# A change to a kernel

A Trainium2 kernel in raw Bass. Each change is traced through the code before it is run; then its result is given, and at the end why.

## The inputs

From the reference program:

~~~python
kernel_name = 'mk_sandwich_d1_jaxref_r4_d1c13b'
_drawn_inputs = setup_inputs
def setup_inputs(seed: int=0):
    np.random.seed(seed)
    _w = jnp.asarray
    def _L0_attn_setup():
        import jax, jax.numpy as jnp
        import numpy as np
        EMBED_DIM = 512
        NUM_HEADS = 16
        HEAD_DIM = EMBED_DIM // NUM_HEADS
        WINDOW = 128
        THETA = 10000.0
        def _rope_cos_sin(seq_len, dim, dtype):
            inv_freq = 1.0 / THETA ** (jnp.arange(0, dim, 2, dtype=jnp.float32) / dim)
            t = jnp.arange(seq_len, dtype=jnp.float32)
            angles = t[:, None] * inv_freq[None, :]
            angles = jnp.repeat(angles, 2, axis=-1)
            return (jnp.cos(angles).astype(dtype), jnp.sin(angles).astype(dtype))
        def _rotate_half(x):
            x2 = x.reshape(*x.shape[:-1], x.shape[-1] // 2, 2)
            rot = jnp.stack([-x2[..., 1], x2[..., 0]], axis=-1)
            return rot.reshape(x.shape)
        key = jax.random.key(seed)
        k1, k2, k3, k4 = jax.random.split(key, 4)
        x = jax.random.normal(k1, (2, 512, EMBED_DIM), dtype=jnp.float32)
        scale = 1.0 / np.sqrt(EMBED_DIM)
        W_qkv = jax.random.normal(k2, (EMBED_DIM, 3 * EMBED_DIM), dtype=jnp.float32) * scale
        W_out = jax.random.normal(k3, (EMBED_DIM, EMBED_DIM), dtype=jnp.float32) * scale
        b_out = jax.random.normal(k4, (EMBED_DIM,), dtype=jnp.float32) * 0.01
        return {'x': x, 'W_qkv': W_qkv, 'W_out': W_out, 'b_out': b_out}
    _L0_attn_in = _L0_attn_setup()
    def _L0_ffn_setup():
        import jax, jax.numpy as jnp
        import numpy as np
        D_MODEL = 512
        D_EXPERT = 2048
        EPS = 1e-08
        def ternary_quant(w):
            scale = jnp.mean(jnp.abs(w)) + EPS
            q = jnp.clip(jnp.round(w / scale), -1.0, 1.0) * scale
            return w + jax.lax.stop_gradient(q - w)
        key = jax.random.key(seed)
        k_x, k_up, k_gate, k_down = jax.random.split(key, 4)
        std_in = 1.0 / np.sqrt(D_MODEL)
        std_exp = 1.0 / np.sqrt(D_EXPERT)
        return {'x': jax.random.normal(k_x, (4, 512, D_MODEL), dtype=jnp.float32), 'W_up': jax.random.normal(k_up, (D_EXPERT, D_MODEL), dtype=jnp.float32) * std_in, 'W_gate': jax.random.normal(k_gate, (D_EXPERT, D_MODEL), dtype=jnp.float32) * std_in, 'W_down': jax.random.normal(k_down, (D_MODEL, D_EXPERT), dtype=jnp.float32) * std_exp}
    _L0_ffn_in = _L0_ffn_setup()
    _d = {'L0_attn_x': _L0_attn_in['x'], 'L0_attn_W_qkv': _L0_attn_in['W_qkv'], 'L0_attn_W_out': _L0_attn_in['W_out'], 'L0_attn_b_out': _L0_attn_in['b_out'], 'L0_ffn_W_up': _L0_ffn_in['W_up'], 'L0_ffn_W_gate': _L0_ffn_in['W_gate'], 'L0_ffn_W_down': _L0_ffn_in['W_down']}
    _x0 = _d['L0_attn_x']
    _d['L0_attn_x'] = jax.random.normal(jax.random.fold_in(jax.random.key(seed), 1), (2, 2048, 512), dtype=_x0.dtype)
    del _x0
    return _d
def setup_inputs(seed=0):
    import zlib
    import numpy as np
    out = dict(_drawn_inputs(seed))
    spreads = {}
    factors = {}
    for name, (base, spread) in spreads.items():
        noise = np.random.default_rng([zlib.crc32(name.encode()), seed]).standard_normal(out[name].shape)
        drawn = base * np.exp(spread * noise) if base else spread * noise
        out[name] = jnp.asarray(drawn.astype(out[name].dtype))
    for name, factor in factors.items():
        out[name] = (out[name] * factor).astype(out[name].dtype)
    return out
~~~

## The kernel

This version passes the check below. Parts that the changes do not touch are left out, as marked.

~~~python
from contextlib import ExitStack
import numpy as np
import concourse.bass as bass
from concourse import mybir
P = 128
F32 = mybir.dt.float32
F16 = mybir.dt.float16
I32 = mybir.dt.int32
ALU = mybir.AluOpType
ACT = mybir.ActivationFunctionType
AX = mybir.AxisListType
D = 512
# ... lines 13 to 15 left out
F = 2048
BATCH, SEQ = 2, 2048
TOK = BATCH * SEQ
MT = 512
NM = TOK // MT
TT = MT // P
DC = D // P
# ... lines 23 to 81 left out
        self.jobs = []
# ... lines 83 to 92 left out
def jobs_before(plan, i):
    if plan is FIRST:
        return len(BEFORE)
    return len(BEFORE) + len(FIRST.jobs) - len(MIDDLE.jobs) + i * len(MIDDLE.jobs)
def bank_of(plan, n):
    return (len(BEFORE) + (0 if plan is FIRST else len(FIRST.jobs)) + n) % 2
def tile_of(job, i):
    return i - 1 if is_behind(job) else i + 1 if is_ahead(job) else i
def at_least(engine, semaphore, value):
    if isinstance(value, int) and value <= 0:
        return
    engine.wait_ge(semaphore, value)
def worked_out(engine, *values):
    return [v if isinstance(v, int) else engine.snap(engine.to_reg(v)) for v in values]
def settled(engine, semaphore):
    engine.wait_ge(semaphore, 1)
def layer(nc, x, w_qkv, w_out, b_out, w_up, w_gate, w_down, cos_t, sin_t, bands, ident_in, out):
    with ExitStack() as whole:
# ... lines 111 to 119 stand in the diff
        def ps(name):
# ... lines 121 to 127 stand in the diff
        sinT = sb("sinT", [P, MT])
        band = sb("band", [P, 2 * P])
        band0 = sb("band0", [P, 2 * P])
        xn = sb("xn", [P, TT, D])
        xnT = sb("xnT", [P, DC, MT])
# ... lines 133 to 137 left out
        mv_y = sb("mv_y", [P, TT, 2])
        var_y = sb("var_y", [P, TT])
        rstd_y = sb("rstd_y", [P, TT])
# ... lines 141 to 143 left out
        Qp = sb("Qp", [P, 2, 4, MT], F16)
        Kp = sb("Kp", [P, 2, 4, MT], F16)
        Kc = sb("Kc", [P, H, P], F16)
        vT = sb("vT", [P, MT])
        Vp = sb("Vp", [P, 2, TT, 4, 2 * HD], F16)
        Vc = sb("Vc", [P, H, 2 * HD], F16)
        prob = sb("prob", [P, 4, 2, 2 * P])
        peak = sb("peak", [P, 4, 2])
        rsum = sb("rsum", [P, 2, 4])
        rinv = sb("rinv", [P, 2, 4])
        p_hi = sb("p_hi", [P, 2, 4, P], F16)
        p_lo = sb("p_lo", [P, 2, 4, P], F16)
        o_raw = sb("o_raw", [P, 2, 4, HD])
# ... lines 157 to 164 stand in the diff
        S_ps = [ps("S0"), ps("S1")]
# ... lines 166 to 176 stand in the diff
        job_full = sem("job_full")
        cos_done, swap_done, vT_done, v_hi_done, v_lo_done = (
            sem("cos_done"), sem("swap_done"), sem("vT_done"), sem("v_hi_done"), sem("v_lo_done"))
        xnT_done, oT_done, y_copied = sem("xnT_done"), sem("oT_done"), sem("y_copied")
        sin_done, rot_done, r_hi_done, r_lo_done = sem("sin_done"), sem("rot_done"), sem("r_hi_done"), sem("r_lo_done")
        k_carried, v_carried = sem("k_carried"), sem("v_carried")
        x_stats, x_mv, x_var, x_rstd, xn_done = sem("x_stats"), sem("x_mv"), sem("x_var"), sem("x_rstd"), sem("xn_done")
        y_stats, y_mv, y_var, y_rstd = sem("y_stats"), sem("y_mv"), sem("y_var"), sem("y_rstd")
        z_done, x1_done = sem("z_done"), sem("x1_done")
        def emptied(engine, job, i):
            kind, idx = job
            i = tile_of(job, i)
            if kind in ("Q", "K"):
                at_least(engine, swap_done, 2 * (i * NG + idx) + (1 if kind == "Q" else 2))
            elif kind == "V":
                at_least(engine, vT_done, i * NG + idx + 1)
            elif kind == "VT":
                at_least(engine, v_lo_done, i * NG + idx + 1)
            elif kind == "OT":
                at_least(engine, oT_done, i * NG + idx + 1)
            elif kind == "T":
                at_least(engine, xnT_done, i * DC + idx + 1)
            elif kind == "Y":
                at_least(engine, y_copied, i * TT + idx + 1)
        block = ctx.enter_context(nc.Block())
        @block.sync
# ... lines 203 to 210 stand in the diff
            sp.dma_start(band0[:], bands[0]).then_inc(band0_in, 16)
            sp.dma_start(X[:, TT:2 * TT, :], x_tiles[:, TT:2 * TT, :]).then_inc(x1_in, 16)
            sp.dma_start(Wo[:], w_out.rearrange("(c p) n -> p c n", p=P)).then_inc(wo_in, 16)
            sp.dma_start(bias_bc[:], b_out.rearrange("(a n) -> a n", a=1).to_broadcast([P, D])).then_inc(bias_in, 16)
            sp.dma_start(X[:, 2 * TT:, :], x_tiles[:, 2 * TT:, :]).then_inc(x_rest_in, 16)
            def pack(i, g):
# ... lines 217 to 220 left out
                at_least(sp, q_packed, packed_before)
                sp.dma_start(spill[0].rearrange("s p t -> p s t"), split[:, 0]).then_inc(q_spilled, 16)
                sp.wait_ge(q_spilled, written)
                at_least(sp, score_done, scored)
                for row, part in enumerate((0, 0, 1, 1)):
                    sp.dma_start(Qp[row * HD:(row + 1) * HD, g % 2],
                                 spill[0, part].rearrange("(h d) t -> d h t", h=4)).then_inc(q_packed, 16)
                sp.wait_ge(r_lo_done, k_split)
                at_least(sp, k_packed, packed_before)
                sp.dma_start(spill[1].rearrange("s p t -> p s t"), split[:, 1]).then_inc(k_spilled, 16)
                sp.wait_ge(k_spilled, written)
                at_least(sp, k_carried, carried)
                for row, part in enumerate((0, 1, 0, 1)):
                    sp.dma_start(Kp[row * HD:(row + 1) * HD, g % 2],
                                 spill[1, part].rearrange("(h d) t -> d h t", h=4)).then_inc(k_packed, 16)
            def macro_tile(i, plan):
# ... lines 237 to 242 stand in the diff
                sp.wait_ge(cos_done, rotations)
                sp.wait_ge(sin_done, rotations)
                sp.dma_start(cosT[:], row(cos_t, next_tile)).then_inc(table_in, 16)
                sp.dma_start(sinT[:], row(sin_t, next_tile)).then_inc(table_in, 16)
                pack(i + 1, 0)
                sp.wait_ge(logit_done, used)
                sp.dma_start(band0[:], row(bands, next_tile)).then_inc(band0_in, 16)
                pack(i + 1, 1)
            def row(t, n):
# ... lines 252 to 259 left out
        def _(pool):
            pool.memset(minus_half[:], -0.5).then_inc(set_up, 1)
            pool.memset(Kc[:], 0.0).then_inc(set_up, 1)
            pool.memset(Vc[:], 0.0).then_inc(set_up, 1)
            pool.wait_ge(set_up, 3)
            def rstd_of_x(i):
# ... lines 266 to 268 left out
                pool.tensor_scalar(var_x[:], mv_x[:, :, 1], EPS, None, ALU.add).then_inc(x_var, 1)
                pool.wait_ge(x_var, i + 1)
                pool.tensor_tensor(rstd_x[:], var_x[:], minus_half[:], ALU.pow).then_inc(x_rstd, 1)
            def rstd_of_y(i, t):
# ... lines 273 to 276 left out
                pool.tensor_scalar(var_y[:, t:t + 1], mv_y[:, t, 1:2], EPS, None, ALU.add).then_inc(y_var, 1)
# ... lines 278 to 280 left out
            def rotate(i, g):
                n = 2 * (i * NG + g)
                def times_sin(a):
                    pool.wait_ge(swap_done, n + a + 1)
                    pool.tensor_tensor(swp[:, a, :], swp[:, a, :], sinT[:], ALU.mult).then_inc(sin_done, 1)
                def add(a):
                    pool.wait_ge(cos_done, n + a + 1)
                    pool.wait_ge(sin_done, n + a + 1)
                    pool.tensor_tensor(rot[:, a, :], rot[:, a, :], swp[:, a, :], ALU.add).then_inc(rot_done, 1)
                def low(a):
                    pool.wait_ge(r_hi_done, n + a + 1)
                    pool.tensor_tensor(split[:, a, 1], rot[:, a, :], split[:, a, 0], ALU.subtract).then_inc(r_lo_done, 1)
                times_sin(0)
                add(0)
                times_sin(1)
                low(0)
                add(1)
                low(1)
# ... lines 299 to 305 stand in the diff
                        rstd_of_x(i + 1)
                    if plan is not FIRST:
                        rstd_of_y(i - 1, g)
                    if g < 2:
                        rotate(i, g + 2)
                    elif plan is not LAST:
                        rotate(i + 1, g - 2)
                    if plan is not FIRST:
                        residual(i - 1, g)
            rstd_of_x(0)
            pool.wait_ge(wmax_done, 1)
            pool.partition_all_reduce(wmax_all[:], wmax[:], P, bass.bass_isa.ReduceOp.max).then_inc(wmax_spread, 1)
# ... lines 318 to 328 left out
        def _(act):
            def empty(job, i, number, bank):
                kind, g = job
                n = tile_of(job, i) * NG + g
                if kind == "V":
                    act.wait_ge(job_full, number + 1)
                    nc.scalar.activation(vT[:], J_ps[bank][:], ACT.Copy).then_inc(vT_done, 1)
                elif kind == "VT":
                    act.wait_ge(job_full, number + 1)
                    at_least(act, av_done, (n - 1) * STEPS)
                    at_least(act, v_carried, n - 1)
                    nc.scalar.activation(Vp[:, g % 2, :, :, 0:HD],
                                         J_ps[bank][:].rearrange("p (t h d) -> p t h d", t=TT, h=4),
                                         ACT.Copy).then_inc(v_hi_done, 1)
                elif kind == "OT":
                    act.wait_ge(job_full, number + 1)
# ... lines 345 to 351 stand in the diff
                n = tile_of(job, i) * NG + g
                act.wait_ge(rot_done, 2 * n + a + 1)
                at_least(act, (q_spilled, k_spilled)[a], 16 * n)
                nc.scalar.activation(split[:, a, 0], rot[:, a, :], ACT.Copy).then_inc(r_hi_done, 1)
            def exp(i, u):
                act.wait_ge(logit_done, i * UNITS + u + 1)
                if u % 2 == 0:
                    at_least(act, o_inv, i * (UNITS // 2) + u // 2 - 1)
                for h in range(2):
                    col = 2 * (u % 2) + h
                    e = nc.scalar.activation(prob[:, u % 4, h, :], prob[:, u % 4, h, :], ACT.Exp,
                                             bias=peak[:, u % 4, h:h + 1], scale=-1.0,
                                             accum_out=rsum[:, u // 2 % 2, col:col + 1])
                e.then_inc(exp_done, 1)
            def p_high(i, u):
                act.wait_ge(pt_done, i * UNITS + u + 1)
                at_least(act, av_done, i * UNITS + u - 1)
                nc.scalar.activation(p_hi[:, u % 2, :, :],
                                     PT_ps[u % 2][:].rearrange("p (a k) -> p a k", a=4),
                                     ACT.Copy, scale=P_SCALE).then_inc(p_hi_done, 1)
            def macro_tile(i, plan):
                for u in range(UNITS):
                    if u + 1 < UNITS or plan is not LAST:
                        exp(i, u + 1)
                    for job in plan.ends[u]:
                        n = plan.jobs.index(job)
                        empty(job, i, jobs_before(plan, i) + n, bank_of(plan, n))
                    if u >= 2:
                        rotations = [(job, i) for job in plan.ends[u - 2]]
                    else:
                        rotations = [(job, i - 1) for job in MIDDLE.ends[u - 2]] if plan is not FIRST else []
                    for job, of in rotations:
# ... lines 384 to 389 stand in the diff
                    rotated_high(("Q", 0), -1)
                    rotated_high(("K", 0), -1)
            rotated_high(("Q", 1), -1)
            rotated_high(("K", 1), -1)
            exp(0, 0)
            macro_tile(0, FIRST)
            with act.Fori(1, NM - 1) as i:
                macro_tile(i, MIDDLE)
            macro_tile(NM - 1, LAST)
            done = jobs_before(LAST, NM - 1) + len(LAST.jobs)
            empty(AFTER[0], NM, done, done % 2)
        @block.vector
        def _(dve):
# ... lines 403 to 411 left out
            def layer_norm(i, t):
                dve.wait_ge(x_rstd, i + 1)
                x_row = X[:, bass.ds(i * TT + t, 1), :]
                nc.vector.tensor_scalar(xn[:, t:t + 1, :], x_row, mv_x[:, t, 0:1], rstd_x[:, t:t + 1],
                                        ALU.subtract, ALU.mult).then_inc(xn_done, 1)
            def empty(job, i, number, bank):
# ... lines 418 to 420 left out
                if kind in ("Q", "K"):
                    a = 0 if kind == "Q" else 1
                    dve.wait_ge(job_full, number + 1)
                    dve.wait_ge(table_in, 32 * (tile + 1))
                    at_least(dve, r_lo_done, 2 * n + a - 1)
                    nc.vector.tensor_tensor(rot[:, a, :], J_ps[bank][:], cosT[:], ALU.mult).then_inc(cos_done, 1)
                    nc.vector.stream_shuffle(swp[:, a, :], J_ps[bank][:],
                                             [d ^ 1 for d in range(HD)]).then_inc(swap_done, 1)
                elif kind == "VT":
                    dve.wait_ge(v_hi_done, n + 1)
                    nc.vector.tensor_tensor(Vp[:, g % 2, :, :, HD:2 * HD],
                                            J_ps[bank][:].rearrange("p (t h d) -> p t h d", t=TT, h=4),
                                            Vp[:, g % 2, :, :, 0:HD], ALU.subtract).then_inc(v_lo_done, 1)
                elif kind == "Y":
                    dve.wait_ge(job_full, number + 1)
                    nc.vector.tensor_tensor(y_sb[:, g, :], J_ps[bank][:], bias_bc[:], ALU.add).then_inc(y_copied, 1)
# ... lines 437 to 451 left out
            def p_low(i, u):
                dve.wait_ge(p_hi_done, i * UNITS + u + 1)
                at_least(dve, av_done, i * UNITS + u - 1)
                nc.vector.scalar_tensor_tensor(p_lo[:, u % 2, :, :],
                                               PT_ps[u % 2][:].rearrange("p (a k) -> p a k", a=4), P_SCALE,
                                               p_hi[:, u % 2, :, :], ALU.mult, ALU.subtract).then_inc(p_lo_done, 1)
            def normalise(i, k, plan=None):
# ... lines 459 to 461 left out
                nc.vector.tensor_reduce(
                    o_raw[:, k % 2, :, :],
                    O_ps[k % 2][:, 0:4 * 2 * HD].rearrange("p (h s d) -> p h d s", h=4, s=2),
                    AX.X, ALU.add).then_inc(o_read, 1)
# ... lines 466 to 468 left out
                if t == 0 and plan is not FIRST:
                    before = jobs_before(plan, i)
                    dve.wait_ge(job_full, before + plan.jobs.index(("OT", 3)) + 1 if g == NG - 1 else before)
                nc.vector.scalar_tensor_tensor(
                    o_n[:, g, t, :, :], o_raw[:, k % 2, :, :], o_scale[:],
                    rinv[:, k % 2, :].unsqueeze(2).to_broadcast([P, 4, HD]), ALU.mult, ALU.mult).then_inc(o_norm, 1)
# ... lines 475 to 480 left out
            def y_statistics(i, t):
                dve.wait_ge(y_copied, i * TT + t + 1)
                nc.vector.bn_stats(st_y[:, t, :], y_sb[:, t, :]).then_inc(y_stats, 1)
            def y_moments(i, t):
                stats = worked_out(dve, i * TT + t + 1)[0]
                settled(dve, x0_in)
                dve.wait_ge(y_stats, stats)
# ... lines 488 to 494 stand in the diff
                    g, s = u // STEPS, u % STEPS
                    if u + 2 < UNITS or plan is not LAST:
                        logits(i, u + 2)
                    for job in plan.ends[u]:
                        n = plan.jobs.index(job)
                        empty(job, i, jobs_before(plan, i) + n, bank_of(plan, n))
# ... lines 501 to 503 left out
                    if u == 0 and plan is not FIRST:
# ... lines 505 to 509 left out
                    if plan is not LAST:
                        if 4 <= u < 4 + TT:
                            if u == 4:
                                dve.wait_ge(x1_in if plan is FIRST else x_rest_in, 16)
# ... lines 514 to 518 left out
                    for t in range(TT):
                        if ("Y", t) in plan.jobs:
                            end = next(e for e, jobs in enumerate(plan.ends) if ("Y", t) in jobs)
                            if u == end + 1:
                                y_statistics(i - 1, t)
                                y_moments(i - 1, t)
                            if u == end + 3:
                                y_normalise(i - 1, t)
            dve.wait_ge(x0_in, 16)
            for t in range(TT):
                layer_norm_stats(0, t)
# ... lines 530 to 538 stand in the diff
            dve.wait_ge(scales, 1)
            nc.vector.tensor_scalar(p2[:], p2_bits[:].bitcast(F32), 2.0 ** -33, None, ALU.max).then_inc(scales, 1)
            dve.wait_ge(scales, 2)
            nc.vector.reciprocal(p2_inv[:], p2[:]).then_inc(scales, 1)
            nc.vector.tensor_tensor(p2_sq[:], p2[:], p2[:], ALU.mult).then_inc(scales, 1)
            nc.vector.tensor_scalar(o_scale[:], p2[:], 1.0 / (QKV_SCALE * P_SCALE), None, ALU.mult).then_inc(scales, 1)
            dve.wait_ge(scales, 4)
            nc.vector.tensor_scalar(w_scale[:], p2_inv[:], QKV_SCALE, None, ALU.mult).then_inc(scales, 1)
# ... lines 547 to 554 stand in the diff
            for n, job in enumerate(BEFORE):
                empty(job, -1, n, n % 2)
            logits(0, 0)
            logits(0, 1)
            macro_tile(0, FIRST)
            with dve.Fori(1, NM - 1) as i:
                macro_tile(i, MIDDLE)
            macro_tile(NM - 1, LAST)
# ... lines 563 to 568 stand in the diff
                    y_statistics(i, job[1])
                    y_moments(i, job[1])
            for t in range(TT):
                y_normalise(i, t)
        @block.tensor
        def _(pe):
            def score(i, u):
# ... lines 576 to 580 left out
                at_least(pe, logit_done, i * UNITS + u - 1)
# ... lines 582 to 618 left out
            def work(piece, i, bank):
# ... lines 620 to 623 left out
                if kind in ("Q", "K", "V"):
                    s = "QKV".index(kind)
                    if 0 in chunks:
                        pe.wait_ge(xnT_done, DC * (i + 1))
# ... lines 628 to 650 left out
            def fill(piece, i, plan):
# ... lines 652 to 660 left out
                if e is not None:
                    e.then_inc(job_full, 1)
            def macro_tile(i, plan):
                for u in range(UNITS):
                    if u + 2 < UNITS or plan is not LAST:
                        score(i, u + 2)
                    for piece in plan.steps[u]:
                        fill(piece, i, plan)
                    transpose_probs(i, u)
                    if u > 0:
                        weighted_values(i, u - 1)
# ... lines 672 to 678 stand in the diff
            for n, job in enumerate(BEFORE):
                if n >= 2:
                    emptied(pe, BEFORE[n - 2], -1)
                work((*job, whole_jobs.get(job[0], ())), -1, n % 2).then_inc(job_full, 1)
            score(0, 0)
            score(0, 1)
            macro_tile(0, FIRST)
            with pe.Fori(1, NM - 1) as i:
                macro_tile(i, MIDDLE)
            macro_tile(NM - 1, LAST)
            weighted_values(NM - 1, UNITS - 1)
            done = jobs_before(LAST, NM - 1) + len(LAST.jobs)
            for n, job in enumerate(AFTER):
# ... lines 692 to 698 stand in the diff
            return ctx.enter_context(nc.sbuf_tensor(name, shape, dt))
        ternary = [sb("up_q", [P, DC, F], F16), sb("gate_q", [P, DC, F], F16), sb("down_q", [P, FC, D], F16)]
        up_q, gate_q, down_q = ternary
        w_mean = sb("w_mean", [P, 3])
# ... lines 703 to 709 stand in the diff
        sig = sb("sig", [P, 2, MT])
        su = sb("su", [P, 2, MT])
        hid = sb("hid", [P, 2, MT])
        h_hi = sb("h_hi", [P, 2, MT], F16)
        h_lo = sb("h_lo", [P, 2, MT], F16)
        y_sb = sb("fy_sb", [P, TT, D])
        z_sb = sb("fz_sb", [P, TT, D])
        o_sb = sb("o_sb", [P, TT, D])
        st_x, mv_x = sb("fst_x", [P, TT, 6]), sb("fmv_x", [P, TT, 2])
        st_y, mv_y = sb("fst_y", [P, TT, 6]), sb("fmv_y", [P, TT, 2])
        var_x, rstd_x = sb("fvar_x", [P, TT]), sb("frstd_x", [P, TT])
        var_y, pow_y, rstd_y = sb("fvar_y", [P, TT]), sb("fpow_y", [P, TT]), sb("frstd_y", [P, TT])
        def ps(name):
            return ctx.enter_context(nc.psum_tensor(name, [P, 512], F32))
        def sem(name):
            return ctx.enter_context(nc.semaphore(name))
        U_ps, G_ps = [ps("U0"), ps("U1")], [ps("G0"), ps("G1")]
        Y_ps = [ps(f"Y{t}") for t in range(TT)]
        up_done, gate_done, sig_done, su_done, hid_done = (
            sem("up_done"), sem("gate_done"), sem("sig_done"), sem("su_done"), sem("hid_done"))
        h_hi_done, h_lo_done, down_done = sem("h_hi_done"), sem("h_lo_done"), sem("down_done")
        xt_done, xT_hi_done, xT_lo_done = sem("xt_done"), sem("xT_hi_done"), sem("xT_lo_done")
        x_stats, x_mv, x_var, x_rstd, xn_done = (
            sem("fx_stats"), sem("fx_mv"), sem("fx_var"), sem("fx_rstd"), sem("fxn_done"))
        y_copied, y_stats, y_mv, y_var, y_pow, y_rstd, z_done, o_done = (
            sem("fy_copied"), sem("fy_stats"), sem("fy_mv"), sem("fy_var"), sem("fy_pow"), sem("fy_rstd"),
            sem("fz_done"), sem("o_done"))
        stored = sem("stored")
        T_ps = [U_ps[0], G_ps[0], U_ps[1], G_ps[1]]
        block = ctx.enter_context(nc.Block())
        @block.sync
        def _(sp):
            out_tiles = out.rearrange("b (n p) d -> p (b n) d", p=P)
            def store(m):
                finished, at = worked_out(sp, TT * (m + 1), m * TT)
                sp.wait_ge(o_done, finished)
                sp.dma_start(out_tiles[:, bass.ds(at, TT), :], o_sb[:]).then_inc(stored, 16)
            store(0)
            with sp.Fori(1, NM) as m:
                store(m)
            sp.wait_ge(stored, 16 * NM)
        @block.gpsimd
        def _(pool):
            def rstd_of_x(m):
                moments = worked_out(pool, TT * (m + 1))[0]
                settled(pool, x_mv)
                pool.wait_ge(x_mv, moments)
                pool.tensor_scalar(var_x[:], mv_x[:, :, 1], EPS, None, ALU.add).then_inc(x_var, 1)
                pool.wait_ge(x_var, m + 1)
                pool.tensor_tensor(rstd_x[:], var_x[:], minus_half[:], ALU.pow).then_inc(x_rstd, 1)
            def finish(m):
                moments, uses = worked_out(pool, TT * (m + 1), m + 1)
                settled(pool, x_mv)
                pool.wait_ge(y_mv, moments)
                pool.tensor_scalar(var_y[:], mv_y[:, :, 1], y_scale_sq[:], EPS, ALU.mult, ALU.add).then_inc(y_var, 1)
                pool.wait_ge(y_var, m + 1)
                pool.tensor_tensor(pow_y[:], var_y[:], minus_half[:], ALU.pow).then_inc(y_pow, 1)
                settled(pool, x_mv)
                pool.wait_ge(y_pow, uses)
                pool.tensor_scalar(rstd_y[:], pow_y[:], y_scale[:], None, ALU.mult).then_inc(y_rstd, 1)
                at_least(pool, stored, 16 * m)
                for t in range(TT):
                    pool.wait_ge(z_done, TT * m + t + 1)
                    pool.tensor_tensor(o_sb[:, t:t + 1, :], X[:, bass.ds(m * TT + t, 1), :], z_sb[:, t:t + 1, :],
                                       ALU.add).then_inc(o_done, 1)
            rstd_of_x(0)
            rstd_of_x(1)
            with pool.Fori(0, NM - 2) as m:
                finish(m)
                rstd_of_x(m + 2)
            finish(NM - 2)
            finish(NM - 1)
        @block.scalar
        def _(act):
            def sigmoid(m, c):
                act.wait_ge(up_done, m * FC + c + 1)
                at_least(act, su_done, m * FC + c - 1)
                nc.scalar.activation(sig[:, c % 2, :], U_ps[c % 2][:], ACT.Sigmoid,
                                     scale=sig_scale[:]).then_inc(sig_done, 1)
            def transposed(m, chunks=range(DC)):
                for k in chunks:
                    act.wait_ge(xt_done, m * DC + k + 1)
                    nc.scalar.activation(xT_hi[:, k, :], T_ps[k][:], ACT.Copy, scale=XN_SCALE).then_inc(xT_hi_done, 1)
            def high(m, c):
                act.wait_ge(hid_done, m * FC + c + 1)
                at_least(act, down_done, m * FC + c - 1)
                nc.scalar.activation(h_hi[:, c % 2, :], hid[:, c % 2, :], ACT.Copy).then_inc(h_hi_done, 1)
            def macro_tile(m, last):
                for c in range(FC):
                    if c == FC - 1 and not last:
                        transposed(m + 1, (0, 1))
                    high(m, c)
                    if c + 1 < FC:
                        sigmoid(m, c + 1)
                if not last:
                    transposed(m + 1, (2, 3))
                for t in range(TT):
                    act.wait_ge(down_done, (m + 1) * FC)
                    at_least(act, z_done, (m - 1) * TT + t + 1)
                    nc.scalar.activation(y_sb[:, t, :], Y_ps[t][:], ACT.Copy).then_inc(y_copied, 1)
                if not last:
                    sigmoid(m + 1, 0)
            transposed(0)
            sigmoid(0, 0)
            macro_tile(0, False)
            with act.Fori(1, NM - 1) as m:
                macro_tile(m, False)
            macro_tile(NM - 1, True)
        @block.vector
        def _(dve):
# ... lines 820 to 831 left out
            def transposed(m, chunks=range(DC)):
                for k in chunks:
                    dve.wait_ge(xT_hi_done, m * DC + k + 1)
                    nc.vector.scalar_tensor_tensor(xT_lo[:, k, :], T_ps[k][:], XN_SCALE, xT_hi[:, k, :],
                                                   ALU.mult, ALU.subtract).then_inc(xT_lo_done, 1)
            def hidden(m, c):
                n = m * FC + c
                dve.wait_ge(sig_done, n + 1)
                nc.vector.scalar_tensor_tensor(su[:, c % 2, :], U_ps[c % 2][:], H_SCALE / XN_SCALE ** 2, sig[:, c % 2, :],
                                               ALU.mult, ALU.mult).then_inc(su_done, 1)
# ... lines 842 to 844 left out
                nc.vector.tensor_tensor(hid[:, c % 2, :], G_ps[c % 2][:], su[:, c % 2, :], ALU.mult).then_inc(hid_done, 1)
            def low(m, c):
# ... lines 847 to 849 left out
                nc.vector.tensor_tensor(h_lo[:, c % 2, :], hid[:, c % 2, :], h_hi[:, c % 2, :],
                                        ALU.subtract).then_inc(h_lo_done, 1)
            def y_statistics(m):
                for t in range(TT):
                    dve.wait_ge(y_copied, m * TT + t + 1)
                    nc.vector.bn_stats(st_y[:, t, :], y_sb[:, t, :]).then_inc(y_stats, 1)
                counts = worked_out(dve, *(m * TT + t + 1 for t in range(TT)))
                for t in range(TT):
                    settled(dve, x_stats)
                    dve.wait_ge(y_stats, counts[t])
                    nc.vector.bn_aggr(mv_y[:, t, :], st_y[:, t, :]).then_inc(y_mv, 1)
            def y_normalise(m, t):
                dve.wait_ge(y_rstd, m + 1)
                nc.vector.tensor_scalar(z_sb[:, t, :], y_sb[:, t, :], mv_y[:, t, 0:1], rstd_y[:, t:t + 1],
                                        ALU.subtract, ALU.mult).then_inc(z_done, 1)
# ... lines 865 to 897 left out
        def _(pe):
            def up_gate(m, c):
# ... lines 900 to 902 left out
                for w, dst, done in ((up_q, U_ps[c % 2], up_done), (gate_q, G_ps[c % 2], gate_done)):
                    for k in range(DC):
                        if c == 0:
                            pe.wait_ge(xT_lo_done, DC * m + max(k, 1) + 1)
# ... lines 907 to 937 left out
                if not last:
                    up_gate(m + 1, 0)
            transposes(0, True)
            up_gate(0, 0)
            macro_tile(0, False)
# ... lines 943 to 975 stand in the diff
            for n in range(3):
                pe.wait_ge(partial_done, n + 1)
                pe.matmul(sum_ps[:, n, :], ones[:], partial[:, n, :], start=True, stop=True).then_inc(summed, 1)
        @block.vector
# ... lines 980 to 989 stand in the diff
                nc.vector.tensor_scalar(w_mean[:, n:n + 1], total[:, n:n + 1], 1.0 / COUNT, 1e-8,
                                        ALU.mult, ALU.add).then_inc(mean_done, 1)
                dve.wait_ge(mean_done, n + 1)
                nc.vector.tensor_scalar(half[:, n:n + 1], w_mean[:, n:n + 1], 0.5, None, ALU.mult).then_inc(thresholds, 1)
# ... lines 994 to 1004 stand in the diff
            nc.vector.tensor_tensor(mean_prod[:, 1:2], mean_prod[:, 0:1], w_mean[:, 2:3], ALU.mult).then_inc(prod_done, 1)
            dve.wait_ge(prod_done, 3)
            nc.vector.tensor_scalar(y_scale[:], mean_prod[:, 1:2], 1.0 / H_SCALE, None, ALU.mult).then_inc(prod_done, 1)
            dve.wait_ge(prod_done, 4)
            nc.vector.tensor_tensor(y_scale_sq[:], y_scale[:], y_scale[:], ALU.mult).then_inc(prod_done, 1)
def rope_tables():
    inv_freq = np.float32(1.0) / np.power(np.float32(10000.0), np.arange(0, HD, 2, dtype=np.float32) / np.float32(HD))
    angle = (np.arange(SEQ, dtype=np.float32)[:, None] * inv_freq[None, :]).astype(np.float64)
    sign = np.where(np.arange(HD) % 2 == 0, -1.0, 1.0)
# ... lines 1014 to 1027 left out
def kernel(L0_attn_x, L0_attn_W_qkv, L0_attn_W_out, L0_attn_b_out, L0_ffn_W_up, L0_ffn_W_gate, L0_ffn_W_down):
    import concourse.bacc as bacc
    from concourse.bass_utils import run_bass_kernel_spmd
    cos_t, sin_t = rope_tables()
# ... lines 1032 to 1051 left out
~~~

## The check

Each version is built for the chip and then run in the instruction-level simulator with its race detector on. The run must end, and the outputs must be finite and agree with the reference within bounds. A version can fail by a data race, a semaphore race, a deadlock, NaN or inf, wrong values, a read of memory that it has not written, or a refusal by the build. The simulator fills memory that was never written with NaN and refuses most reads of bytes that still belong to an earlier tile.

## Change 1, to the kernel above

~~~diff
--- before.py
+++ after.py
@@ -111,9 +111,11 @@
         X = whole.enter_context(nc.sbuf_tensor("X", [P, NM * TT, D], F32))
         ident = whole.enter_context(nc.sbuf_tensor("ident", [P, P], F32))
         minus_half = whole.enter_context(nc.sbuf_tensor("minus_half", [P, TT], F32))
-        attention(nc, X, ident, minus_half, x, w_qkv, w_out, b_out, cos_t, sin_t, bands, ident_in)
-        ffn(nc, X, ident, minus_half, w_up, w_gate, w_down, out)
-def attention(nc, X, ident, minus_half, x, w_qkv, w_out, b_out, cos_t, sin_t, bands, ident_in):
+        weights = whole.enter_context(nc.sbuf_tensor("weights", [P, D * F // P], F32))
+        w_up_in = whole.enter_context(nc.semaphore("w_up_in"))
+        attention(nc, X, ident, minus_half, weights, w_up_in, w_up, x, w_qkv, w_out, b_out, cos_t, sin_t, bands, ident_in)
+        ffn(nc, X, ident, minus_half, weights, w_up_in, w_gate, w_down, out)
+def attention(nc, X, ident, minus_half, weights, w_up_in, w_up, x, w_qkv, w_out, b_out, cos_t, sin_t, bands, ident_in):
     with ExitStack() as ctx:
         def sb(name, shape, dt=F32):
             return ctx.enter_context(nc.sbuf_tensor(name, shape, dt))
@@ -121,7 +123,7 @@
             return ctx.enter_context(nc.psum_tensor(name, [P, 512], F32))
         def sem(name):
             return ctx.enter_context(nc.semaphore(name))
-        W = sb("W", [P, 3, DC, D])
+        W = weights[:, 0:3 * DC * D].rearrange("p (s c n) -> p s c n", s=3, c=DC)
         Wo = sb("Wo", [P, DC, D])
         bias_bc = sb("bias_bc", [P, D])
         cosT = sb("cosT", [P, MT])
@@ -157,8 +159,8 @@
         o_n = sb("o_n", [P, NG, TT, 4, HD])
         oT = sb("oT", [P, NG, MT])
         y_sb = sb("y_sb", [P, TT, D])
-        z_sb = sb("z_sb", [P, TT, D])
         wmax, wmax_all, p2, p2_inv, p2_sq = (sb(n, [P, 1]) for n in ("wmax", "wmax_all", "p2", "p2_inv", "p2_sq"))
+        wmax_parts = sb("wmax_parts", [P, 3])
         p2_bits = sb("p2_bits", [P, 1], I32)
         w_scale, neg_score_scale, o_scale = (sb(n, [P, 1]) for n in ("w_scale", "neg_score_scale", "o_scale"))
         spill = nc.dram_tensor("spill", [2, 2, P, MT], F16).ap()
@@ -166,11 +168,12 @@
         PT_ps = [ps("PT0"), ps("PT1")]
         O_ps = [ps("O0"), ps("O1")]
         J_ps = [ps("J0"), ps("J1")]
-        x0_in, x1_in, x_rest_in, w_in, wo_in = sem("x0_in"), sem("x1_in"), sem("x_rest_in"), sem("w_in"), sem("wo_in")
+        x0_in, x1_in, x_rest_in, wo_in = sem("x0_in"), sem("x1_in"), sem("x_rest_in"), sem("wo_in")
+        w_in = [sem(f"w_{part}_in") for part in "qkv"]
         const_in, bias_in, table_in, band0_in = sem("const_in"), sem("bias_in"), sem("table_in"), sem("band0_in")
         q_spilled, k_spilled, q_packed, k_packed = sem("q_spilled"), sem("k_spilled"), sem("q_packed"), sem("k_packed")
-        set_up, wmax_done, wmax_spread, scales, w_scaled = (
-            sem("set_up"), sem("wmax_done"), sem("wmax_spread"), sem("scales"), sem("w_scaled"))
+        set_up, wmax_parts_done, wmax_done, wmax_spread, scales = (
+            sem("set_up"), sem("wmax_parts_done"), sem("wmax_done"), sem("wmax_spread"), sem("scales"))
         score_done, logit_done, exp_done, pt_done = sem("score_done"), sem("logit_done"), sem("exp_done"), sem("pt_done")
         p_hi_done, p_lo_done, av_done = sem("p_hi_done"), sem("p_lo_done"), sem("av_done")
         o_read, o_inv, o_norm = sem("o_read"), sem("o_inv"), sem("o_norm")
@@ -203,8 +206,9 @@
         def _(sp):
             x_tiles = x.rearrange("b (n p) d -> p (b n) d", p=P)
             sp.dma_start(X[:, 0:TT, :], x_tiles[:, 0:TT, :]).then_inc(x0_in, 16)
-            sp.dma_start(W[:], w_qkv.rearrange("s (c p) n -> p s c n", p=P)).then_inc(w_in, 16)
             sp.dma_start(ident[:], ident_in).then_inc(const_in, 16)
+            for part in range(3):
+                sp.dma_start(W[:, part], w_qkv[part].rearrange("(c p) n -> p c n", p=P)).then_inc(w_in[part], 16)
             sp.dma_start(band[:], bands[1]).then_inc(const_in, 16)
             sp.dma_start(cosT[:], cos_t[0]).then_inc(table_in, 16)
             sp.dma_start(sinT[:], sin_t[0]).then_inc(table_in, 16)
@@ -237,6 +241,9 @@
                 pack(i, 2)
                 pack(i, 3)
                 if plan is LAST:
+                    sp.wait_ge(job_full, jobs_before(plan, i) + plan.jobs.index(("V", 3)) + 1)
+                    sp.dma_start(weights[:].rearrange("p (c n) -> p c n", n=F),
+                                 w_up.rearrange("(c p) n -> p c n", p=P)).then_inc(w_up_in, 16)
                     return
                 rotations, next_tile = worked_out(sp, 2 * NG * (i + 1), i + 1)
                 used = worked_out(sp, i * UNITS + (NG - 1) * STEPS + 2)[0]
@@ -299,7 +306,7 @@
             def residual(i, t):
                 pool.wait_ge(z_done, TT * i + t + 1)
                 row = X[:, bass.ds(i * TT + t, 1), :]
-                pool.tensor_tensor(row, row, z_sb[:, t:t + 1, :], ALU.add).then_inc(x1_done, 1)
+                pool.tensor_tensor(row, row, y_sb[:, t:t + 1, :], ALU.add).then_inc(x1_done, 1)
             def macro_tile(i, plan):
                 for g in range(NG):
                     if plan is not LAST and g == 1:
@@ -345,7 +352,8 @@
                     nc.scalar.activation(oT[:, g, :], J_ps[bank][:], ACT.Copy).then_inc(oT_done, 1)
                 elif kind == "T":
                     act.wait_ge(job_full, number + 1)
-                    nc.scalar.activation(xnT[:, g, :], J_ps[bank][:], ACT.Copy).then_inc(xnT_done, 1)
+                    nc.scalar.activation(xnT[:, g, :], J_ps[bank][:], ACT.Identity,
+                                         scale=w_scale[:]).then_inc(xnT_done, 1)
             def rotated_high(job, i):
                 kind, g = job
                 a = "QK".index(kind)
@@ -384,6 +392,7 @@
                         if job[0] in ("Q", "K"):
                             rotated_high(job, of)
                     p_high(i, u)
+            act.wait_ge(scales, 7)
             for n, job in enumerate(BEFORE):
                 empty(job, -1, n, n % 2)
                 if job == ("V", 0):
@@ -488,7 +497,7 @@
                 nc.vector.bn_aggr(mv_y[:, t, :], st_y[:, t, :]).then_inc(y_mv, 1)
             def y_normalise(i, t):
                 dve.wait_ge(y_rstd, i * TT + t + 1)
-                nc.vector.tensor_scalar(z_sb[:, t, :], y_sb[:, t, :], mv_y[:, t, 0:1], rstd_y[:, t:t + 1],
+                nc.vector.tensor_scalar(y_sb[:, t, :], y_sb[:, t, :], mv_y[:, t, 0:1], rstd_y[:, t:t + 1],
                                         ALU.subtract, ALU.mult).then_inc(z_done, 1)
             def macro_tile(i, plan):
                 for u in range(UNITS):
@@ -530,9 +539,12 @@
             layer_norm_moments(0)
             for t in range(TT):
                 layer_norm(0, t)
-            dve.wait_ge(w_in, 16)
-            nc.vector.tensor_reduce(wmax[:], W[:].rearrange("p s c n -> p (s c n)"), AX.X, ALU.max,
-                                    apply_absolute_value=True).then_inc(wmax_done, 1)
+            for part in range(3):
+                dve.wait_ge(w_in[part], 16)
+                nc.vector.tensor_reduce(wmax_parts[:, part:part + 1], W[:, part].rearrange("p c n -> p (c n)"), AX.X,
+                                        ALU.max, apply_absolute_value=True).then_inc(wmax_parts_done, 1)
+            dve.wait_ge(wmax_parts_done, 3)
+            nc.vector.tensor_reduce(wmax[:], wmax_parts[:], AX.X, ALU.max).then_inc(wmax_done, 1)
             dve.wait_ge(wmax_spread, 1)
             nc.vector.tensor_scalar(p2_bits[:], wmax_all[:].bitcast(I32), 0x7F800000, None,
                                     ALU.bitwise_and).then_inc(scales, 1)
@@ -547,8 +559,6 @@
             nc.vector.tensor_scalar(neg_score_scale[:], p2_sq[:], -float(np.float32(HD ** -0.5)) / QKV_SCALE ** 2,
                                     None, ALU.mult).then_inc(scales, 1)
             dve.wait_ge(scales, 7)
-            for s in range(3):
-                nc.vector.tensor_scalar(W[:, s], W[:, s], w_scale[:], None, ALU.mult).then_inc(w_scaled, 1)
             dve.wait_ge(const_in, 32)
             dve.wait_ge(bias_in, 16)
             dve.wait_ge(set_up, 3)
@@ -563,6 +573,7 @@
             i = NM - 1
             normalise(i, UNITS // 2 - 1)
             done = jobs_before(LAST, i) + len(LAST.jobs)
+            dve.wait_ge(x1_done, TT * (NM - 1))
             for n, job in enumerate(AFTER):
                 empty(job, NM, done + n, (done + n) % 2)
                 if job[0] == "Y":
@@ -672,7 +683,8 @@
                     elif plan is not FIRST:
                         weighted_values(i - 1, UNITS - 1)
             pe.wait_ge(const_in, 32)
-            pe.wait_ge(w_scaled, 3)
+            for part in range(3):
+                pe.wait_ge(w_in[part], 16)
             pe.wait_ge(set_up, 3)
             pe.wait_ge(wo_in, 16)
             whole_jobs = {"Q": (0, 1, 2, 3), "K": (0, 1, 2, 3), "V": (0, 1, 2, 3), "Y": (0, 1, 2, 3)}
@@ -692,7 +704,7 @@
                 before = (LAST.jobs + AFTER)[len(LAST.jobs) + n - 2]
                 emptied(pe, before, NM if before in AFTER and n >= 2 else NM - 1)
                 work((*job, whole_jobs.get(job[0], ())), NM, (done + n) % 2).then_inc(job_full, 1)
-def ffn(nc, X, ident, minus_half, w_up, w_gate, w_down, out):
+def ffn(nc, X, ident, minus_half, weights, w_up_in, w_gate, w_down, out):
     FC = F // P
     with ExitStack() as ctx:
         def sb(name, shape, dt=F32):
@@ -703,7 +715,7 @@
         sig_scale = sb("sig_scale", [P, 1])
         y_scale = sb("y_scale", [P, 1])
         y_scale_sq = sb("y_scale_sq", [P, 1])
-        quantise(nc, ternary, w_mean, sig_scale, y_scale, y_scale_sq, (w_up, w_gate, w_down))
+        quantise(nc, ternary, w_mean, sig_scale, y_scale, y_scale_sq, weights, w_up_in, (w_gate, w_down))
         xn = sb("fxn", [P, TT, D])
         xT_hi = sb("xT_hi", [P, DC, MT], F16)
         xT_lo = sb("xT_lo", [P, DC, MT], F16)
@@ -943,33 +955,52 @@
             with pe.Fori(1, NM - 1) as m:
                 macro_tile(m, False)
             macro_tile(NM - 1, True)
-def quantise(nc, ternary, w_mean, sig_scale, y_scale, y_scale_sq, weights):
+def quantise(nc, ternary, w_mean, sig_scale, y_scale, y_scale_sq, weights_up, w_up_in, weights):
     COUNT = D * F
     WIDTH = COUNT // P
     PARTS = 16
     with ExitStack() as ctx:
         def sb(name, shape, dt=F32):
             return ctx.enter_context(nc.sbuf_tensor(name, shape, dt))
-        stage = sb("stage", [P, 2, WIDTH])
-        below = sb("below", [P, WIDTH], F16)
+        FIRST_PART = 3 * WIDTH // 4
+        w_gate_here, w_down_here = sb("w_gate_here", [P, WIDTH]), sb("w_down_here", [P, FIRST_PART])
         ones = sb("ones", [P, P])
         partial = sb("partial", [P, 3, PARTS])
         total = sb("total", [P, 3])
         half, minus_half_mean = sb("half", [P, 3]), sb("minus_half_mean", [P, 3])
         mean_prod = sb("mean_prod", [P, 2])
         sum_ps = ctx.enter_context(nc.psum_tensor("sum_ps", [P, 3, PARTS], F32))
-        names = ("w_staged0", "w_staged1", "w_staged2", "ones_set", "partial_done", "summed", "total_done",
+        names = ("w_gate_in", "w_down_in", "w_down_rest_in", "ones_set", "partial_done", "summed", "total_done",
                  "mean_done", "thresholds", "below_done", "ternary_done", "prod_done")
-        (w0, w1, w2, ones_set, partial_done, summed, total_done, mean_done, thresholds, below_done, ternary_done,
-         prod_done) = (ctx.enter_context(nc.semaphore(n)) for n in names)
-        staged = (w0, w1, w2)
+        (w_gate_in, w_down_in, w_down_rest_in, ones_set, partial_done, summed, total_done,
+         mean_done, thresholds, below_done, ternary_done, prod_done) = (ctx.enter_context(nc.semaphore(n)) for n in names)
+        pieces = (((weights_up[:], 0, WIDTH, w_up_in),),
+                  ((w_gate_here[:], 0, WIDTH, w_gate_in),),
+                  ((w_down_here[:], 0, FIRST_PART, w_down_in),
+                   (weights_up[:, 0:WIDTH - FIRST_PART], FIRST_PART, WIDTH, w_down_rest_in)))
+        flat = [t[:].rearrange("p c n -> p (c n)") for t in ternary]
         block = ctx.enter_context(nc.Block())
         @block.sync
         def _(sp):
-            for n, w in enumerate(weights):
-                at_least(sp, ternary_done, n - 1)
-                sp.dma_start(stage[:, n % 2, :].rearrange("p (c n) -> p c n", n=w.shape[1]),
-                             w.rearrange("(c p) n -> p c n", p=P)).then_inc(staged[n], 16)
+            for n in (1, 2):
+                w = weights[n - 1].rearrange("(c p) n -> p c n", p=P)
+                cols = weights[n - 1].shape[1]
+                for where, begin, end, here in pieces[n]:
+                    if here is w_down_rest_in:
+                        sp.wait_ge(ternary_done, 1)
+                    sp.dma_start(where.rearrange("p (c n) -> p c n", n=cols),
+                                 w[:, begin // cols:end // cols]).then_inc(here, 16)
+        @block.scalar
+        def _(act):
+            part = WIDTH // PARTS
+            for n in range(3):
+                for where, begin, end, here in pieces[n]:
+                    act.wait_ge(here, 16)
+                    for k in range(begin // part, end // part):
+                        e = nc.scalar.activation(flat[n][:, k * part:(k + 1) * part],
+                                                 where[:, k * part - begin:(k + 1) * part - begin],
+                                                 ACT.Abs, accum_out=partial[:, n, k:k + 1])
+                e.then_inc(partial_done, 1)
         @block.tensor
         def _(pe):
             pe.wait_ge(ones_set, 1)
@@ -980,10 +1011,6 @@
         def _(dve):
             nc.vector.memset(ones[:], 1.0).then_inc(ones_set, 1)
             for n in range(3):
-                w = stage[:, n % 2, :]
-                dve.wait_ge(staged[n], 16)
-                nc.vector.tensor_reduce(partial[:, n, :], w.rearrange("p (a b) -> p a b", a=PARTS), AX.X, ALU.add,
-                                        apply_absolute_value=True).then_inc(partial_done, 1)
                 dve.wait_ge(summed, n + 1)
                 nc.vector.tensor_reduce(total[:, n:n + 1], sum_ps[:, n, :], AX.X, ALU.add).then_inc(total_done, 1)
                 dve.wait_ge(total_done, n + 1)
@@ -994,11 +1021,14 @@
                 nc.vector.tensor_scalar(minus_half_mean[:, n:n + 1], w_mean[:, n:n + 1], -0.5, None,
                                         ALU.mult).then_inc(thresholds, 1)
                 dve.wait_ge(thresholds, 2 * n + 2)
-                nc.vector.tensor_scalar(below[:], w, minus_half_mean[:, n:n + 1], None, ALU.is_lt).then_inc(below_done, 1)
-                dve.wait_ge(below_done, n + 1)
-                flat = ternary[n][:].rearrange("p c n -> p (c n)")
-                nc.vector.scalar_tensor_tensor(flat, w, half[:, n:n + 1], below[:],
-                                               ALU.is_gt, ALU.subtract).then_inc(ternary_done, 1)
+                for where, begin, end, _ in pieces[n]:
+                    nc.vector.tensor_scalar(flat[n][:, begin:end], where, minus_half_mean[:, n:n + 1], None,
+                                            ALU.is_lt).then_inc(below_done, 1)
+                for k, (where, begin, end, _) in enumerate(pieces[n]):
+                    dve.wait_ge(below_done, n + k + 1)
+                    e = nc.vector.scalar_tensor_tensor(flat[n][:, begin:end], where, half[:, n:n + 1],
+                                                       flat[n][:, begin:end], ALU.is_gt, ALU.subtract)
+                e.then_inc(ternary_done, 1)
             nc.vector.tensor_scalar(sig_scale[:], w_mean[:, 0:1], 1.0 / XN_SCALE, None, ALU.mult).then_inc(prod_done, 1)
             nc.vector.tensor_tensor(mean_prod[:, 0:1], w_mean[:, 0:1], w_mean[:, 1:2], ALU.mult).then_inc(prod_done, 1)
             dve.wait_ge(prod_done, 2)
~~~

### Trace

1. The diff, hunk by hunk.
   - `layer`: new outer `weights` [P, 8192] F32 and semaphore `w_up_in`, passed to both phases.
   - `attention`: `W` becomes a view of `weights` columns 0 to 6143; `z_sb` goes; `wmax_parts` [P,3] comes; `w_in` becomes three semaphores; `w_scaled` goes; `wmax_parts_done` comes.
   - SP: `ident` loads earlier, W in three DMAs, and in LAST `w_up` is loaded over `weights`.
   - Pool `residual` and DVE `y_normalise` use `y_sb` in place of `z_sb`.
   - ACT: `xnT` is scaled by `w_scale`, after `act.wait_ge(scales, 7)`.
   - DVE: maximum in three parts, W scaling removed, new `x1_done` wait before AFTER.
   - PE: waits on `w_in`, not `w_scaled`.
   - `quantise`: staging replaced by `pieces`; ACT makes the absolute sums; `flat[n]` is scratch, then result.

2. Space, phase by phase. In attention, `weights` adds 32768 B, while W (3*4*512*4 = 24576 B) and `z_sb` (8192 B) go, so the net is 0 plus `wmax_parts`, 12 B before padding. The larger printed tiles, with `rot`, `swp` and `split` taken as 4 KiB each, come to about 205.5 KiB, and small tiles add under 1 KiB; the Trainium skill's SBUF page gives about 208 KiB usable. The quantise phase holds X 64, `weights` 32, ternary 48, `w_gate_here` 32 and `w_down_here` 24 KiB: 200 KiB plus about 1.3 KiB. The FFN proper holds 64+32+48+56 = 200 KiB plus about 1 KiB. More than 5 KiB remains in both FFN phases, and attention barely grows.

3. W load and reduction. `W[:, part]` is [P,4,512], and so is the rearranged `w_qkv[part]`. Each part has its own semaphore reaching 16. DVE waits for each, reduces into column `part`, waits `wmax_parts_done` 3, then reduces to `wmax`. The parts are already absolute, so a plain maximum is right. `const_in` 32 still covers both constants whatever their order.

4. Does moving the scale change values? Formerly W was multiplied by `w_scale`; now `xnT` is, through Identity with a [P,1] scale, and Q, K and V all take `xnT` against W. The product is the same. `w_scale` is QKV_SCALE times an inverse power of two. The scale is one value on all partitions because `wmax_all` comes from the all-reduce.

5. Is `w_scale` written before ACT reads it? Increments on `scales`: mask 1, max 2, reciprocal, square and `o_scale` 5, `w_scale` 6, `neg_score_scale` 7. ACT waits for 7 before its first `empty`. DVE needs only the first X load, the W DMAs, pool's `rstd_of_x(0)` and the all-reduce to get there, none of which needs ACT. No cycle.

6. PE lost `w_scaled`. Could a matmul use W too early? It waits for 16 on each `w_in`. DVE no longer writes W, so no write conflicts with PE. Q, K and V also wait `xnT_done`, which follows the scales.

7. The overwrite of W by `w_up`. SP waits for `job_full` to count ("V",3) of LAST. Are Q3 and K3 past? The preceding `pack(i, 3)` waits on `r_lo_done` for that group's K, which follows its matmul and the earlier rotations. V0 to V2 could be later only if the plan ran V3 ahead of them; the plan construction is left out, but the counts `i * NG + idx + 1` on `vT_done` require ascending order. MATMULs complete in program order by the TensorE page. DVE's early reads of W precede through scales, `xnT` and `job_full`. The overwrite closes.

8. Is the SP wait reachable? V3 depends on nothing this DMA produces, and SP returns afterwards. `w_up_in` and `weights` live in the outer stack, so the transfer may run past the attention block; ACT waits `w_up_in` 16 before using it.

9. `y_sb` in place. Tile row t: Y writes it, bn_stats reads it, `y_normalise` overwrites it after `y_rstd`, which depends on the statistics; pool reads it after `z_done`. Input and output patterns are identical. The new hazard: the next tile's Y writes row t while pool's residual still reads it.

10. AFTER: can Y of tile 7 overtake residual of tile 6? `x1_done` must reach 4*7 = 28, exactly the residuals of tiles 0 to 6. Pool's LAST pass needs `z_done` of tile 6, which DVE produces inside LAST macro_tile, before this wait. Ordered, and no deadlock.

11. The middle, macro tile i. Y(t) of tile i-1 must follow residual(i-2, t). Pool runs residual(i-2, 0..2) before `rstd_of_y(i-2, 1..3)`, which DVE awaited in the previous pass. Row 3 remains: residual(i-2,3) is last in pool's pass i-1. Pool's next work is `rstd_of_y(i-1,0)`, then `rotate(i,2)`. DVE emptying Q3 waits `r_lo_done` 2*(4i+3)-1 = 8i+5, the low half of group 2, issued after that residual; `y_normalise(i-1,0)` also lies after it. If Y3 comes after either, pool's order covers it. The positions of Y3, and lines 505 to 509, are left out. The GPSIMD page says consecutive Pool instructions do not synchronise different cores, but each core keeps its own order and the later semaphore needs every core, so the residual has finished. The row-3 question stays a residual risk without a demonstrated failure.

12. Quantise loads. `w_gate` is [512,2048]: four chunks into 8192 columns. `w_down` is [2048,512]: chunks 0:12 into 6144 columns and 12:16 into `weights_up[:, 0:2048]`. That last DMA waits `ternary_done` 1, the last DVE read of `w_up`; ACT's reads precede it through `partial_done` and `summed`. No read of the old bytes remains.

13. ACT sums. `part` is 512; k runs 0..15 for up and gate, 0..11 then 12..15 for down, with `where` offset by `begin`: k=12 reads 0:512, k=15 reads 1536:2048. All 16 columns of `partial[:, n]` are written. Only the last ACTIVATE increments, and ACT is strict FIFO by the TensorE page. The accumulator adds fp32 results by the activation-table page, so the F16 scratch output does not round the sums.

14. DVE thresholds. `flat[n]` gets `is_lt` after `summed`, hence after ACT's scratch writes. `below_done` becomes 1; 2; 3, 4; the waits are n+k+1: 1; 2; 3, 4. Then (w > half) - below in place gives 1, 0 or -1. DVE sees the loaded weights through ACT and PE. `ternary_done` 1 depends only on the up weight, so the late down load makes no cycle.

15. New operands: scalar and vector instructions on SBUF, fp32 accumulator, [P,1] scalars, at most two vector inputs starting at partition 0. No PSUM write is added, and no quadrant differs.

16. Weighing: no certain fault follows. The riskiest accesses are the `w_up` overwrite, closed by `job_full` for ("V",3) with `pack(i, 3)` before it, and row 3 of `y_sb`, held by pool order if Y3 comes after Q3 or the first normalisation. The forecast is a pass, with a data race on `y_sb` as the main alternative.

Verdict before the run: it passes the check (chance of passing: 80 in 100).

### Result

The version failed with a data race.

~~~text
PsumBankConflict: PSUM bank conflict (core 0): PE WRITE(sum_ps) and the earlier DVE READ(sum_ps) both use PSUM bank 0, partitions 0-31, and nothing orders them: the earlier instruction is DVE instruction #2125 and engine PE is only synchronized with DVE instructions through #2124.
Prior Instruction I-6445 : DVE TensorReduce wait:S[summed]>=1 out=[dt.float32@total_set:[[3, 128], [1, 1]]] in=[dt.float32@sum_ps_set:[[48, 128], [1, 16]]] op=AluOpType.add axis=AxisListType.X  update:S[total_done]++1
Current Instruction I-6438 :  PE Matmult wait:S[partial_done]>=2 out=[dt.float32@sum_ps_set+16:[[48, 128], [1, 16]]] in=[dt.float32@partial_set+16:[[48, 128], [1, 16]], dt.float32@ones_set:[[128, 128], [1, 128]]] start_tensor_calc=True stop_tensor_calc=True tile_size=(128, 128) tile_position=(0, 0)  update:S[summed]++1
~~~

## Trying a fix

The message sets PE's matmul for n = 1 (`partial_done` >= 2, output `sum_ps_set+16`) against DVE's earlier reduction for n = 0 (`summed` >= 1, update of `total_done`). The three 16-column rows of `sum_ps` take 192 B, one bank, so disjoint columns still collide. Before the change DVE itself raised `partial_done` for n = 1, after its read of row 0, which ordered PE behind that read. The change moved that increment to ACT in `e.then_inc(partial_done, 1)`; PE now knows DVE only through `ones_set`, raised by the memset just before the reduction, which fits #2124 before #2125. Matmul n must follow `total_done` n. A wait on PE supplies this for n = 1 and n = 2 and leaves ACT's sums free to run ahead; gating ACT would hold work that touches no PSUM.

~~~diff
--- before.py
+++ after.py
@@ -1007,4 +1007,5 @@
             for n in range(3):
                 pe.wait_ge(partial_done, n + 1)
+                at_least(pe, total_done, n)
                 pe.matmul(sum_ps[:, n, :], ones[:], partial[:, n, :], start=True, stop=True).then_inc(summed, 1)
         @block.vector
~~~

The reduction for row n-1 raises `total_done` to n on completion, so each later matmul follows the read; `at_least` emits nothing for n = 0. That reduction needs only `summed` n, from the preceding matmul, so no cycle arises. No space is added. The read of row 2 precedes the block's end. What remains is a fault that this one hid, such as row 3 of `y_sb` or the in-place ternary pass; a pass is likelier. Chance of passing: 86 in 100.

The patched version passed the check.

The run confirms that the wait closes the reported pair and that no further failure showed; the patched version was not run on a chip. The patch cures the fault and gives up only an overlap that one bank forbids. Three tensors in separate banks would also serve. "needs only `summed` n" is too narrow: the row 1 reduction also follows DVE's waits for n = 0, which are `summed` 1, from the first matmul, and counts that DVE itself raises, so no cycle arises.

## Why change 1 failed

The rule is on the Trainium skill's PSUM page: two engines that access one bank and quadrant at the same time collide even at disjoint columns. Before the change, DVE's program order and its increment of `partial_done` protected the bank. Afterwards ACT's sums for n = 1 wait only for `w_gate_in`. For n = 2 the last piece's load waits `ternary_done` 1, which orders only the read for n = 0. A chip could raise `PSUM_COLLISION` with wrong read data if the accesses overlap in time.

The trace in hindsight. Step 13 followed the moved sums only through `where`, `k` and `partial`, and looked at no order but ACT's own; step 14 then took "DVE sees the loaded weights through ACT and PE" without asking what now orders PE behind DVE. No step listed what the removed DVE `tensor_reduce` had ordered besides the sums. Step 15's "No PSUM write is added" is true but missed that an existing PSUM write had lost its ordering. The shape of `sum_ps` and PE's single wait in the loop were printed, and would have shown it. Step 16 said "no certain fault follows" and named only the `w_up` overwrite and row 3 of `y_sb` as the riskiest accesses.

Step 14's ordering of `flat[n]` after ACT's scratch writes holds. Step 11's row-3 question is not a fault that the check found: the patched version leaves those lines as they were and passes.

To carry over. When a producer moves from one engine to another, list every wait its semaphore served indirectly: here `partial_done` also kept PE from writing a PSUM bank that DVE was reading. Disjoint columns of one bank do not separate two engines.
